# A change to a kernel

A Trainium2 kernel in raw Bass. Each change is traced through the code before it is run; then its result is given, and at the end why.

## The inputs

From the reference program:

~~~python
kernel_name = 'mk_seq_postln_d1_jaxref_r8_5776bb'
_drawn_inputs = setup_inputs
def setup_inputs(seed: int=0):
    np.random.seed(seed)
    _w = jnp.asarray
    def _L0_attn_setup():
        import jax, jax.numpy as jnp
        import numpy as np
        EMBED_DIM = 128
        VALUE_DIM = 256
        NUM_HEADS = 8
        KEY_DIM = EMBED_DIM // NUM_HEADS
        HEAD_DIM = VALUE_DIM // NUM_HEADS
        EPS = 1e-05
        B, S = (2, 256)
        def _xavier(k, shape, gain):
            a = gain * np.sqrt(6.0 / (shape[0] + shape[1]))
            return jax.random.uniform(k, shape, jnp.float32, -a, a)
        def _rel_pos(slen):
            lin = jnp.linspace(0.0, 1.0, KEY_DIM // 2)
            angle = jnp.repeat(1.0 / 10000.0 ** lin, 2)
            decay = jnp.log1p(-2.0 ** (-5.0 - jnp.arange(NUM_HEADS, dtype=jnp.float32)))
            idx = jnp.arange(slen, dtype=jnp.float32)
            sin = jnp.sin(idx[:, None] * angle[None, :])
            cos = jnp.cos(idx[:, None] * angle[None, :])
            diff = idx[:, None] - idx[None, :]
            m = jnp.where(diff[None] >= 0, jnp.exp(diff[None] * decay[:, None, None]), 0.0)
            m = m / jnp.sqrt(m.sum(-1, keepdims=True))
            return (sin, cos, m)
        def _rotate_every_two(x):
            x1 = x[..., ::2]
            x2 = x[..., 1::2]
            return jnp.stack((-x2, x1), axis=-1).reshape(x.shape)
        key = jax.random.key(seed)
        ks = jax.random.split(key, 6)
        g = 2.0 ** (-2.5)
        return {'x': jax.random.normal(ks[0], (B, S, EMBED_DIM), jnp.float32), 'wq': _xavier(ks[1], (EMBED_DIM, EMBED_DIM), g), 'wk': _xavier(ks[2], (EMBED_DIM, EMBED_DIM), g), 'wv': _xavier(ks[3], (EMBED_DIM, VALUE_DIM), g), 'wg': _xavier(ks[4], (EMBED_DIM, VALUE_DIM), g), 'wo': _xavier(ks[5], (VALUE_DIM, EMBED_DIM), 1.0)}
    _L0_attn_in = _L0_attn_setup()
    def _L0_ffn_setup():
        import jax, jax.numpy as jnp
        import numpy as np
        E = 8
        H = 128
        F = 128
        K = 2
        B, T = (2, 128)
        key = jax.random.key(seed)
        k1, k2, k3, k4 = jax.random.split(key, 4)
        return {'hidden_states': jax.random.normal(k1, (B, T, H), dtype=jnp.float32), 'router_weight': jax.random.normal(k2, (E, H), dtype=jnp.float32), 'gate_up_proj': jax.random.normal(k3, (E, 2 * F, H), dtype=jnp.float32), 'down_proj': jax.random.normal(k4, (E, H, F), dtype=jnp.float32)}
    _L0_ffn_in = _L0_ffn_setup()
    _d = {'L0_attn_x': _L0_attn_in['x'], 'L0_attn_wq': _L0_attn_in['wq'], 'L0_attn_wk': _L0_attn_in['wk'], 'L0_attn_wv': _L0_attn_in['wv'], 'L0_attn_wg': _L0_attn_in['wg'], 'L0_attn_wo': _L0_attn_in['wo'], 'L0_ffn_router_weight': _L0_ffn_in['router_weight'], 'L0_ffn_gate_up_proj': _L0_ffn_in['gate_up_proj'], 'L0_ffn_down_proj': _L0_ffn_in['down_proj']}
    _x0 = _d['L0_attn_x']
    _d['L0_attn_x'] = jax.random.normal(jax.random.fold_in(jax.random.key(seed), 1), (8, 1024, 128), dtype=_x0.dtype)
    del _x0
    return _d
def setup_inputs(seed=0):
    import zlib
    import numpy as np
    out = dict(_drawn_inputs(seed))
    spreads = {}
    factors = {}
    for name, (base, spread) in spreads.items():
        noise = np.random.default_rng([zlib.crc32(name.encode()), seed]).standard_normal(out[name].shape)
        drawn = base * np.exp(spread * noise) if base else spread * noise
        out[name] = jnp.asarray(drawn.astype(out[name].dtype))
    for name, factor in factors.items():
        out[name] = (out[name] * factor).astype(out[name].dtype)
    return out
~~~

## The kernel

This version passes the check below. Parts that the changes do not touch are left out, as marked.

~~~python
from contextlib import ExitStack
import numpy as np
import concourse.bass as bass
from concourse import mybir
F32 = mybir.dt.float32
F32R = mybir.dt.float32r
BF16 = mybir.dt.bfloat16
I32 = mybir.dt.int32
ALU = mybir.AluOpType
ACT = mybir.ActivationFunctionType
AX_X = mybir.AxisListType.X
ds = bass.ds
B, S, D = 8, 1024, 128
H, KD, HD = 8, 16, 32
V = H * HD
HA = HD + 1
E, F = 8, 128
P = 128
POS = S // P
PAIRS = POS // 2
NPAIR = B * PAIRS
GROUPS = NPAIR // 2
# ... lines 23 to 26 left out
NEWTON_LINKS = 2 + 3 * 3 + 1
LN_STATS, LN_COMBINE, LN_APPLY = 4, 6, 4
C_ID, C_TRI, C_DECAY = 0, 128, 256
C_GAMMA = C_DECAY + H * HA
# ... lines 31 to 38 stand in the diff
    decay = np.log1p(-2.0 ** (-5.0 - np.arange(H)))
    c[:, C_ID:C_ID + P] = np.eye(P)
    c[:, C_TRI:C_TRI + P] = t[:, None] <= t[None, :]
    head = t // KD
    block = (head[:, None] == np.arange(H)[None, :]) * np.exp(P * decay)[None, :]
    c[:, C_DECAY:C_GAMMA] = np.repeat(block, HA, axis=1)
    c[:, C_GAMMA] = np.exp(P * decay)[head]
    c[:, C_EVEN] = head % 2 == 0
    c[:, C_ODD] = head % 2 == 1
    i = np.arange(S)
# ... lines 49 to 59 stand in the diff
    sign = np.where(np.arange(KD) % 2 == 0, -1.0, 1.0)
    kscale = KD ** -0.5 * np.exp(-(i % P)[:, None] * decay)
    out = []
    for table in (np.cos(phase), np.sin(phase) * sign):
        q = np.tile(table, (1, H))
# ... lines 65 to 71 stand in the diff
    eng.wait_ge(sem, value)
def within(n, end):
    return not isinstance(n, int) or 0 <= n < end
class Chain:
    def __init__(self, eng, sem, base):
        self.eng, self.sem, self.base, self.n = eng, sem, base, 0
    def step(self, ins):
        self.n += 1
        ins.then_inc(self.sem, 1)
    def wait(self):
        wait(self.eng, self.sem, self.base + self.n)
    def __call__(self, ins):
        self.step(ins)
        self.wait()
# ... lines 86 to 97 left out
def layernorm_stats(dve, chain, rows, stats):
    for c, x in enumerate(rows):
        chain.step(dve.bn_stats(out=stats[:, c, :], in_=x))
def layernorm_combine(dve, chain, stats, mv, v, t):
    mean, half = mv[:, :, 0], mv[:, :, 1]
    chain.wait()
    chain.step(dve.scalar_tensor_tensor(out=v[:], in0=stats[:, :, 2], scalar=D * EPS, in1=stats[:, :, 5],
                                        op0=ALU.add, op1=ALU.add))
    chain.step(dve.tensor_tensor(mean, stats[:, :, 1], stats[:, :, 4], ALU.add))
    chain(dve.tensor_tensor(half, stats[:, :, 1], stats[:, :, 4], ALU.subtract))
    chain.step(dve.scalar_tensor_tensor(out=t[:], in0=half, scalar=0.25, in1=half, op0=ALU.mult, op1=ALU.mult))
    chain(dve.tensor_scalar(mean, mean, 0.5, None, ALU.mult))
    chain.step(dve.scalar_tensor_tensor(out=v[:], in0=v[:], scalar=1.0 / D, in1=t[:], op0=ALU.mult, op1=ALU.add))
def layernorm_apply(dve, chain, rows, mv, r, outs):
    for c, x in enumerate(rows):
        chain.step(dve.tensor_scalar(outs[c], x, mv[:, c, 0:1], r[:, c:c + 1], ALU.subtract, ALU.mult))
# ... lines 114 to 119 stand in the diff
        def _(sp):
            sp.dma_start(T["consts"][:], args["consts"]).then_inc(ld, 16)
            sp.dma_start(T["wall"][:], args["wall"]).then_inc(loads[0], 16)
            sp.dma_start(T["rw"][:], args["rw"]).then_inc(loads[1], 16)
# ... lines 124 to 129 stand in the diff
        @block.scalar
        def _(act):
            act.wait_ge(loads[0], 16)
# ... lines 133 to 144 stand in the diff
                dve.memset(T[n][:].bitcast(F32), 0.0).then_inc(done, 1)
            dve.wait_ge(loads[1], 16)
            dve.wait_ge(done, 2)
            dve.tensor_copy(T["rw_hi"][:, 0:E], T["rw"][:]).then_inc(done, 1)
            dve.wait_ge(done, 3)
            dve.tensor_tensor(T["rw_lo"][:, 0:E], T["rw"][:], T["rw_hi"][:, 0:E].bitcast(F32),
                              ALU.subtract).then_inc(done, 1)
# ... lines 152 to 159 stand in the diff
    ident = con[:, C_ID:C_ID + P]
    tri = con[:, C_TRI:C_TRI + P].rearrange("p (o i) -> p o i", o=1).broadcast_to([P, 4, P])
    par_mask = [con[:, C_EVEN:C_EVEN + 1], con[:, C_ODD:C_ODD + 1]]
    xT = [sb(f"xT{i}", [P, 2 * P], F32) for i in range(2)]
    xT_hi = [sb(f"xT_hi{i}", [P, 2 * P], F32R) for i in range(2)]
    xT_lo = [sb(f"xT_lo{i}", [P, 2 * P], F32R) for i in range(2)]
    x_tok = [sb(f"x_tok{i}", [P, 4, D], F32) for i in range(2)]
    rot_a, rot_b = sb("rot_a", [P, 4 * D], F32), sb("rot_b", [P, 4 * D], F32)
    qk_tok = [sb(f"qk_tok{i}", [P, 2, 2 * D], F32) for i in range(2)]
    v32, v_hi, v_lo = T["v32"], T["v_hi"], T["v_lo"]
    gate = [sb(f"gate{i}", [P, 4, V], F32) for i in range(2)]
# ... lines 171 to 174 left out
    k_lo = [sb(f"k_lo{i}", [P, 2, P], F32R) for i in range(2)]
    s32 = [sb(f"s32_{g}", [P, 4 * P], F32) for g in range(4)]
# ... lines 177 to 183 stand in the diff
    rms_v, rms_t = sb("rms_v", [P, 4 * H], F32), sb("rms_t", [P, 4 * H], F32)
    rms_r = sb("rms_r", [P, 4 * H], F32)
    gated = sb("gated", [P, 4, V], F32)
    gT = sb("gT", [P, 4, 2, P], F32)
# ... lines 188 to 194 stand in the diff
    xT_loaded = [sem(f"xT_loaded{i}") for i in range(2)]
    x_tok_loaded = [sem(f"x_tok_loaded{i}") for i in range(2)]
    xhi_done, xlo_done = sem("xhi_done"), sem("xlo_done")
    qk_proj, vg_proj = sem("qk_proj"), sem("vg_proj")
    rope_done, qktok_done, qkT_done = sem("rope_done"), sem("qktok_done"), sem("qkT_done")
    qkhi_done, qklo_done = sem("qkhi_done"), sem("qklo_done")
    v_done, vlo_done = sem("v_done"), sem("vlo_done")
    scores_done, s32_done = sem("scores_done"), sem("s32_done")
# ... lines 203 to 209 stand in the diff
    lgT_done, lgT_read, lg_done, lg_read = sem("lgT_done"), sem("lgT_read"), sem("lg_done"), sem("lg_read")
    ln_r_done = sem("ln_r_done")
    RMS_SUM = 3
    RMS_LINKS = RMS_SUM + NEWTON_LINKS
    LN_LINKS = 1 + LN_STATS + LN_COMBINE + LN_APPLY
    def steps(eng, body):
        for pp in range(-3, PAIRS):
            body(0, pp)
        for pp in range(PAIRS):
# ... lines 219 to 222 left out
        for pp in range(PAIRS):
            body(B - 1, pp)
        for pp in range(PAIRS + 1):
            body(B, pp)
    def tail(b, pp):
        g = 2 * b + pp // 2
        if pp % 2 == 0:
            return g - 1, g - 2, g - 3
        return g - 1, g - 2
    def kv_before(b, pp):
        return (POS - 1) * b + min(2 * max(pp, 0), POS - 1)
    with nc.Block() as block:
        @block.sync
        def _(sp):
            def body(b, pp):
                n = PAIRS * b + pp
                if within(n + 3, NPAIR):
                    j = (pp + 1) % 2
                    wait(sp, xhi_done, n + 2)
                    wait(sp, xlo_done, n + 2)
                    sp.dma_start(xT[j][:], args["xT"][:, ds((n + 3) * 2 * P, 2 * P)]).then_inc(xT_loaded[j], 16)
                if within(n, NPAIR) and pp % 2 == 1:
                    g = 2 * b + pp // 2
                    wait(sp, ln_chain, LN_LINKS * (g - 2) + 1)
# ... lines 247 to 251 left out
        def _(pe):
# ... lines 253 to 256 left out
            def project_vg(n, i, c):
                x = slice(c * P, (c + 1) * P)
                three_pass(ps_vg[:], xT_hi[i][:, x], xT_lo[i][:, x], T["wall_hi"][:, 2 * D:],
                           T["wall_lo"][:, 2 * D:]).then_inc(vg_proj, 1)
            def tail_part(b, pp, part):
                if pp % 2 == 0:
                    g = tail(b, pp)[2]
                    if part == 0 and within(g, GROUPS):
                        pe.wait_ge(lgT_read, g + 1)
                        for c in range(4):
                            mm = pe.transpose(ps_t[:, c * P:(c + 1) * P], lgT[:, c * P:(c + 1) * P], ident)
                        mm.then_inc(lg_done, 1)
                    return
                g = tail(b, pp)[0]
                if not within(g, GROUPS):
                    return
                if part == 0:
                    pe.wait_ge(gated_done, g + 1)
                    wait(pe, h1hi_done, g)
                    wait(pe, h1lo_done, g)
                else:
                    pe.wait_ge(gT_read, 2 * g + 1)
                for k in range(4):
                    mm = pe.transpose(ps_t[:, k * P:(k + 1) * P],
                                      gated[:, 2 * part + k // 2, (k % 2) * P:(k % 2 + 1) * P], ident)
                mm.then_inc(gT_done, 1)
            def project_out(b, pp):
                g = tail(b, pp)[0]
                if within(g, GROUPS):
                    pe.wait_ge(gT_read, 2 * g + 2)
                    for c in range(4):
                        for k in range(2):
                            mm = pe.matmul(ps_t[:, c * P:(c + 1) * P], gT[:, c, k, :], T["wo"][:, k * D:(k + 1) * D],
                                           start=(k == 0), stop=(k == 1))
                    mm.then_inc(wo_done, 1)
            def body(b, pp):
                n = PAIRS * b + pp
                i, j = pp % 2, (pp + 1) % 2
                main, front = within(n, NPAIR), within(n + 1, NPAIR)
                ahead = within(n + 2, NPAIR)
                def update(c):
                    pos = 2 * pp + c
# ... lines 299 to 305 stand in the diff
                    pe.wait_ge(vlo_done, m + 1)
                    wait(pe, osb_done, 2 * m)
                    for h in range(H):
                        if c == 0 and h % 2 == 0:
                            pe.wait_ge(shi_done, 4 * n + h // 2 + 1)
                            pe.wait_ge(slo_done, 4 * n + h // 2 + 1)
# ... lines 312 to 318 stand in the diff
                            pe.wait_ge(kv_read, (POS - 1) * b + 1)
                        else:
                            pe.wait_ge(state_done, (POS - 2) * b + pos - 1)
                        mm = pe.matmul(ps_o[:, 0:H * HA], q32[pp % PAIRS][:, c, :], state[pos % 2][:],
                                       start=False, stop=True, skip_group_check=True)
                    mm.then_inc(o_done, 1)
                def first_vg():
                    if ahead:
                        wait(pe, v_done, 6 * (n + 2))
# ... lines 328 to 336 stand in the diff
                    for c in range(2):
# ... lines 338 to 348 stand in the diff
                if ahead:
                    pe.wait_ge(xhi_done, n + 3)
                    pe.wait_ge(xlo_done, n + 3)
                    for c in range(2):
                        x = slice(c * P, (c + 1) * P)
# ... lines 354 to 359 stand in the diff
                        pe.wait_ge(h1hi_done, routed + 1)
                        pe.wait_ge(h1lo_done, routed + 1)
                        if within(summed, GROUPS):
                            pe.wait_ge(ln_chain, LN_LINKS * summed + 1)
                        at = ds(routed * GT, GT)
                        three_pass(ps_t[:], T["rw_hi"][:], T["rw_lo"][:], T["h1T_hi"][:, at],
                                   T["h1T_lo"][:, at]).then_inc(lgT_done, 1)
                else:
                    g = tail(b, pp)[1]
                    if within(g, GROUPS):
# ... lines 370 to 385 stand in the diff
                if ahead:
                    pe.wait_ge(qktok_done, n + 3)
                    for k in range(4):
                        mm = pe.transpose(ps_qk[:, k * P:(k + 1) * P],
# ... lines 390 to 414 stand in the diff
                g = tail(b, pp)[2 if pp % 2 == 0 else 0]
                if not within(g, GROUPS):
                    return
                if pp % 2 == 1:
                    if part == 0:
                        wait(act, wo_done, g)
                    act.wait_ge(gT_done, 2 * g + part + 1)
                    act.activation(gT[:, 2 * part:2 * part + 2, :, :],
                                   ps_t[:].rearrange("p (c k i) -> p c k i", c=2, k=2), ACT.Copy
                                   ).then_inc(gT_read, 1)
                elif part == 0:
                    act.wait_ge(lg_done, g + 1)
                    act.activation(T["logits"][:, ds(g * 4 * E, 4 * E)].rearrange("p (c e) -> p c e", e=E),
                                   ps_t[:].rearrange("p (c e) -> p c e", e=P)[:, :, 0:E], ACT.Copy).then_inc(lg_read, 1)
            def body(b, pp):
                n = PAIRS * b + pp
                i, j = pp % 2, (pp + 1) % 2
                main, front = within(n, NPAIR), within(n + 1, NPAIR)
                q = ps_qk[:, 0:2 * P].rearrange("p (c i) -> p c i", c=2)
                k = ps_qk[:, 2 * P:].rearrange("p (c i) -> p c i", c=2)
                def upper_scores(g):
                    if front:
                        wait(act, o_done, 2 * n)
                        act.wait_ge(s32_done, 4 * (n + 1) + g + 1)
                        act.activation(s_hi[j][g][:], s32[g][:], ACT.Copy).then_inc(shi_done, 1)
                def upper_qk():
                    if within(n + 2, NPAIR):
# ... lines 442 to 445 left out
                        act.activation(k_hi[i][:], k, ACT.Copy).then_inc(qkhi_done, 1)
                        act.activation(q32[(pp + 2) % PAIRS][:], q, ACT.Copy).then_inc(qkhi_done, 1)
                def read_o(c):
                    if not main:
                        return
                    m = 2 * n + c
                    act.wait_ge(o_done, m + 1)
                    o = ps_o[:, 0:H * HA].rearrange("p (h a) -> p h a", a=HA)
# ... lines 454 to 461 stand in the diff
                    wait(act, lg_done, g)
                    act.activation(lgT[:], ps_t[:], ACT.Copy).then_inc(lgT_read, 1)
# ... lines 464 to 491 stand in the diff
            def body(b, pp):
                n = PAIRS * b + pp
                i, j = pp % 2, (pp + 1) % 2
                main, front = within(n, NPAIR), within(n + 1, NPAIR)
                def lower_scores(g):
                    if front:
                        wait(pool, o_done, 2 * n)
# ... lines 499 to 515 stand in the diff
                    if within(summed, GROUPS):
# ... lines 517 to 533 stand in the diff
        @block.vector
        def _(dve):
            def body(b, pp):
                n = PAIRS * b + pp
                i, j = pp % 2, (pp + 1) % 2
                main, front = within(n, NPAIR), within(n + 1, NPAIR)
                even = pp % 2 == 0
                rooted, summed = (tail(b, pp)[0], tail(b, pp)[1]) if even else (-1, -1)
                gating, applied = (-1, -1) if even else tail(b, pp)
                newton = Chain(dve, rms_chain, RMS_LINKS * rooted + RMS_SUM)
                def newton_link():
# ... lines 545 to 551 stand in the diff
                rows = [resid[:, c, :] for c in range(4)]
                def product_read(c):
                    pos, m = 2 * pp + c, 2 * n + c
                    newton_link()
                    if pos < POS - 1:
                        dve.wait_ge(kv_done, (POS - 1) * b + pos + 1)
# ... lines 558 to 564 stand in the diff
                    pos, m = 2 * pp + c, 2 * n + c
                    newton_link()
                    if 0 < pos < POS - 1:
# ... lines 568 to 574 stand in the diff
                        newton_link()
                        dve.wait_ge(scores_done, 4 * (n + 1) + g + 1)
                        wait(dve, slo_done, 4 * n + g + 1)
# ... lines 578 to 591 stand in the diff
                    wait(dve, qktok_done, n + 2)
                    at = slice((pp + 2) % PAIRS * 4 * D, ((pp + 2) % PAIRS + 1) * 4 * D)
                    two = "p (d t) -> p d t"
                    dve.tensor_tensor(rot_a[:], ps_qk[:], T["cos"][:, at], ALU.mult).then_inc(rope_done, 1)
# ... lines 596 to 631 stand in the diff
                    q = ps_qk[:, 0:2 * P].rearrange("p (c i) -> p c i", c=2)
                    k = ps_qk[:, 2 * P:].rearrange("p (c i) -> p c i", c=2)
                    for par in range(2):
                        dve.scalar_tensor_tensor(out=q_lo[i][:, :, par, :], in0=q, scalar=par_mask[par],
                                                 in1=q_hi[i][:, :, par, :].bitcast(F32), op0=ALU.mult,
                                                 op1=ALU.subtract).then_inc(qklo_done, 1)
                        newton_link()
                    dve.tensor_tensor(k_lo[i][:], k, k_hi[i][:].bitcast(F32), ALU.subtract).then_inc(qklo_done, 1)
                if main:
                    state_update(1)
                    for c in range(2):
                        newton_link()
                        dve.wait_ge(osb_done, 2 * (2 * n + c + 1))
# ... lines 645 to 662 left out
def routing(nc, sb, ps, sem, args, T):
    W = NCH * E
    lg = T["logits"]
    con = T["consts"]
# ... lines 667 to 684 left out
    with nc.Block() as block:
        @block.sync
        def _(sp):
# ... lines 688 to 748 left out
def experts(nc, sb, ps, sem, args, T):
    con = T["consts"]
    ident = con[:, C_ID:C_ID + P]
# ... lines 752 to 759 left out
    ln_st, ln_mv = sb("ln2_st", [P, 4, 6], F32), sb("ln2_mv", [P, 4, 2], F32)
    ln_v, ln_t, ln_r = (sb(f"ln2_{c}", [P, 4], F32) for c in "vtr")
# ... lines 762 to 770 left out
    ln_chain, ln_r_done = sem("ln2_chain"), sem("ln2_r_done")
    stored = [sem(f"stored{i}") for i in range(2)]
    LN_LINKS = LN_STATS + LN_COMBINE + LN_APPLY
# ... lines 774 to 786 left out
    with nc.Block() as block:
# ... lines 788 to 872 left out
        def _(dve):
            def body(t, k):
# ... lines 875 to 895 left out
                rows = [z_tok[:, c * P:(c + 1) * P] for c in range(4)]
# ... lines 897 to 903 left out
                if k % E == 5 and within(done, GROUPS):
                    dve.wait_ge(ln_chain, LN_LINKS * done + LN_STATS + LN_COMBINE)
                    dve.wait_ge(ln_r_done, done + 1)
# ... lines 907 to 911 left out
        def _(sp):
            def store(g, i):
                sp.wait_ge(ln_chain, LN_LINKS * (g + 1))
# ... lines 915 to 919 left out
            for i in range(2):
                sp.wait_ge(stored[i], 16 * TURNS)
def build(nc, args):
    T = {}
    with ExitStack() as keep:
        def pool_of(stack):
            def sb(name, shape, dt):
                return stack.enter_context(nc.sbuf_tensor(name, shape, dt))
            def ps(name, shape):
                return stack.enter_context(nc.psum_tensor(name, shape, F32))
            return sb, ps
        def sem(name):
            return keep.enter_context(nc.semaphore(name))
        sb, _ = pool_of(keep)
        T["consts"] = sb("consts", [P, C_END], F32)
        T["sel"] = sb("sel", [2 * E, E * P], F32R)
# ... lines 936 to 939 left out
        with ExitStack() as own:
            sb, ps = pool_of(own)
            for n, w in (("wo", 2 * D), ("cos", POS * 2 * D), ("sin", POS * 2 * D)):
                T[n] = sb(n, [P, w], F32)
# ... lines 944 to 953 stand in the diff
        T["experts_hi"] = pool_of(keep)[0]("experts_hi", [P, E * 3 * F], F32R)
        T["experts_lo"] = pool_of(keep)[0]("experts_lo", [P, E * 3 * F], F32R)
        with ExitStack() as own:
            routing(nc, *pool_of(own), sem, args, T)
        with ExitStack() as own:
            experts(nc, *pool_of(own), sem, args, T)
# ... lines 960 to 966 stand in the diff
        "x": np.ascontiguousarray(x),
        "xT": np.ascontiguousarray(x.T),
        "wall": np.ascontiguousarray(np.concatenate([a["L0_attn_" + n] for n in ("wq", "wk", "wv", "wg")], axis=1)),
        "wo": np.ascontiguousarray(a["L0_attn_wo"].reshape(2, P, D).transpose(1, 0, 2).reshape(P, 2 * D)),
# ... lines 971 to 977 stand in the diff
            for n, v in arrays.items()}
    args["out"] = nc.dram_tensor("out_y", (B * S, D), F32, kind="ExternalOutput").ap()
    build(nc, args)
    r = run_bass_kernel_spmd(nc, [{f"in_{n}": v for n, v in arrays.items()}], core_ids=[0])
    return r.results[0]["out_y"].reshape(B, S, D)
~~~

## The check

Each version is built for the chip and then run in the instruction-level simulator with its race detector on. The run must end, and the outputs must be finite and agree with the reference within bounds. A version can fail by a data race, a semaphore race, a deadlock, NaN or inf, wrong values, a read of memory that it has not written, or a refusal by the build. The simulator fills memory that was never written with NaN and refuses most reads of bytes that still belong to an earlier tile.

## Change 1, to the kernel above

~~~diff
--- before.py
+++ after.py
@@ -31,8 +31,7 @@
 C_EVEN, C_ODD = C_GAMMA + 1, C_GAMMA + 2
 C_GUARD = C_ODD + 1
 C_IDX = C_GUARD + POS * H
-C_SEL = C_IDX + E
-C_END = C_SEL + E * P
+C_END = C_IDX + E
 def shape_constants():
     c = np.zeros((P, C_END), np.float32)
     t = np.arange(P)
@@ -49,11 +48,10 @@
     total = (1 - np.exp((i[:, None] + 1) * decay)) / (1 - np.exp(decay))
     guard = HD * EPS * total * np.exp(-2 * (i % P)[:, None] * decay)
     c[:, C_GUARD:C_IDX] = guard.reshape(POS, P, H).transpose(1, 0, 2).reshape(P, POS * H)
-    c[:, C_IDX:C_SEL] = E - np.arange(E)
-    sel = np.zeros((P, E, P))
+    c[:, C_IDX:] = E - np.arange(E)
+    sel = np.zeros((2 * E, E, P), np.float32)
     for e in range(E):
         sel[e, e] = sel[E + e, e] = 1
-    c[:, C_SEL:] = sel.reshape(P, E * P)
     at = np.arange(KD // 2, dtype=np.float32) * np.float32(1 / (KD // 2 - 1))
     angle = np.repeat((1 / 10000.0 ** at.astype(np.float64)).astype(np.float32), 2)
     phase = (i.astype(np.float32)[:, None] * angle[None, :]).astype(np.float64)
@@ -65,7 +63,7 @@
         k = (kscale[:, :, None] * table[:, None, :]).reshape(S, H * KD)
         both = np.concatenate([q, k], axis=1).reshape(POS, P, 2 * D)
         out.append(both.transpose(1, 0, 2).reshape(P, POS * 2 * D).astype(np.float32))
-    return c, out[0], out[1]
+    return c, out[0], out[1], sel.reshape(2 * E, E * P)
 def wait(eng, sem, value):
     if isinstance(value, int) and value <= 0:
         return
@@ -114,6 +112,7 @@
 def setup(nc, sb, sem, args, T):
     ld, done = sem("const_loaded"), sem("split_done")
     loads = [sem(f"weights_loaded{i}") for i in range(5)]
+    sel_loaded = sem("sel_loaded")
     part, ones = sem("hi_part_done"), sem("ones_done")
     with nc.Block() as block:
         @block.sync
@@ -124,6 +123,7 @@
             sp.dma_start(T["wo"][:], args["wo"]).then_inc(loads[2], 16)
             sp.dma_start(T["cos"][:], args["cos"]).then_inc(loads[3], 16)
             sp.dma_start(T["sin"][:], args["sin"]).then_inc(loads[4], 16)
+            sp.dma_start(T["sel_staging"][:], args["sel"]).then_inc(sel_loaded, 16)
             sp.wait_ge(ld, 16)
             for s in loads:
                 sp.wait_ge(s, 16)
@@ -133,12 +133,12 @@
             act.activation(T["wall_hi"][:], T["wall"][:], ACT.Copy).then_inc(part, 1)
         @block.gpsimd
         def _(pool):
-            for n in range(2):
+            for n in range(PAIRS):
                 pool.memset(T["v32"][n][:, :, :, HD:HA], 1.0).then_inc(ones, 1)
                 pool.memset(T["v_hi"][n][:, :, :, HD:HA], 1.0).then_inc(ones, 1)
                 pool.memset(T["v_lo"][n][:, :, :, HD:HA], 0.0).then_inc(ones, 1)
             pool.memset(T["minus_half"][:], -0.5).then_inc(ones, 1)
-            pool.wait_ge(ones, 7)
+            pool.wait_ge(ones, 3 * PAIRS + 1)
         @block.vector
         def _(dve):
             for n in ("rw_hi", "rw_lo"):
@@ -152,8 +152,8 @@
             dve.wait_ge(part, 1)
             dve.tensor_tensor(T["wall_lo"][:], T["wall"][:], T["wall_hi"][:].bitcast(F32),
                               ALU.subtract).then_inc(done, 1)
-            dve.wait_ge(ld, 16)
-            dve.tensor_copy(T["sel"][:], T["consts"][0:2 * E, C_SEL:]).then_inc(done, 1)
+            dve.wait_ge(sel_loaded, 16)
+            dve.tensor_copy(T["sel"][:], T["sel_staging"][:]).then_inc(done, 1)
             dve.wait_ge(done, 6)
 def attention(nc, st, sb, ps, sem, args, T):
     con = T["consts"]
@@ -177,7 +177,7 @@
     s_hi = [[sb(f"s_hi{i}_{g}", [P, 4 * P], BF16) for g in range(4)] for i in range(2)]
     s_lo = [[sb(f"s_lo{i}_{g}", [P, 4 * P], BF16) for g in range(4)] for i in range(2)]
     state = [sb(f"state{i}", [P, H * HA], F32) for i in range(2)]
-    kv_masked = sb("kv_masked", [P, H * HA], F32)
+    kv_masked = [sb(f"kv_masked{i}", [P, H * HA], F32) for i in range(2)]
     o_sb = [sb(f"o_sb{i}", [P, 4, H, HA], F32) for i in range(2)]
     o_sq = [sb(f"o_sq{i}", [P, H, HD], F32) for i in range(2)]
     o_ms = [sb(f"o_ms{i}", [P, 4, H], F32) for i in range(2)]
@@ -188,7 +188,6 @@
     resid = sb("resid", [P, 4, D], F32)
     ln_st, ln_mv = sb("ln_st", [P, 4, 6], F32), sb("ln_mv", [P, 4, 2], F32)
     ln_v, ln_t, ln_r = (sb(f"ln_{c}", [P, 4], F32) for c in "vtr")
-    h1 = sb("h1", [P, 4, D], F32)
     lgT = sb("lgT", [P, GT], F32)
     ps_s = [ps(f"ps_s{g}", [P, 4 * P]) for g in range(4)]
     ps_o, ps_vg, ps_qk, ps_t = ps("ps_o", [P, 4 * P]), ps("ps_vg", [P, 4 * P]), ps("ps_qk", [P, 4 * P]), ps("ps_t", [P, 4 * P])
@@ -203,7 +202,7 @@
     shi_done, slo_done = sem("shi_done"), sem("slo_done")
     kv_done, kv_read, state_done = sem("kv_done"), sem("kv_read"), sem("state_done")
     o_done, osb_done, ms_done = sem("o_done"), sem("osb_done"), sem("ms_done")
-    rms_chain, gate_done, gated_done = sem("rms_chain"), sem("gate_done"), sem("gated_done")
+    rms_chain, go_done, gated_done = sem("rms_chain"), sem("go_done"), sem("gated_done")
     gT_done, gT_read, wo_done = sem("gT_done"), sem("gT_read"), sem("wo_done")
     ln_chain, h1T_done = sem("ln_chain"), sem("h1T_done")
     h1hi_done, h1lo_done = sem("h1hi_done"), sem("h1lo_done")
@@ -299,7 +298,7 @@
                     if pos < POS - 1:
                         wait(pe, kv_read, (POS - 1) * b + pos)
                         pe.matmul(ps_vg[:, 0:H * HA], qk_tok[i][:, c, D:2 * D],
-                                  v32[i][:, c, :, :].rearrange("p h a -> p (h a)"),
+                                  v32[pp % PAIRS][:, c, :, :].rearrange("p h a -> p (h a)"),
                                   start=True, stop=True).then_inc(kv_done, 1)
                 def values(c):
                     pos, m = 2 * pp + c, 2 * n + c
@@ -312,7 +311,7 @@
                         cols = slice((2 * c + h % 2) * P, (2 * c + h % 2 + 1) * P)
                         o = ps_o[:, h * HA:(h + 1) * HA]
                         for k, (s, v) in enumerate(((s_hi, v_hi), (s_hi, v_lo), (s_lo, v_hi))):
-                            mm = pe.matmul(o, s[i][h // 2][:, cols], v[i][:, c, h, :], start=(h == 0 and k == 0),
+                            mm = pe.matmul(o, s[i][h // 2][:, cols], v[pp % PAIRS][:, c, h, :], start=(h == 0 and k == 0),
                                            stop=(pos == 0), skip_group_check=True)
                     if pos:
                         if pos == 1:
@@ -328,9 +327,9 @@
                         wait(pe, kv_read, kv_before(b, pp + 1))
                         project_vg(n + 2, i, 0)
                 def second_vg():
-                    if front:
-                        pe.wait_ge(v_done, 6 * (n + 1) + 3)
-                        project_vg(n + 1, j, 1)
+                    if ahead:
+                        pe.wait_ge(v_done, 6 * (n + 2) + 3)
+                        project_vg(n + 2, i, 1)
                 def scores(g):
                     wait(pe, s32_done, 4 * n + g + 1)
                     rows = slice(32 * g, 32 * g + 32)
@@ -338,11 +337,11 @@
                         mm = three_pass(ps_s[g][:, c * 2 * P:(c + 1) * 2 * P], k_hi[j][rows, c, :],
                                         k_lo[j][rows, c, :], q_hi[j][rows, c, :, :], q_lo[j][rows, c, :, :])
                     mm.then_inc(scores_done, 1)
-                second_vg()
                 if front and main:
                     pe.wait_ge(v_done, 6 * (n + 2))
                 if main:
                     update(0)
+                    update(1)
                 if front:
                     pe.wait_ge(qkhi_done, 4 * (n + 2))
                     pe.wait_ge(qklo_done, 3 * (n + 2))
@@ -354,6 +353,10 @@
                         mm = three_pass(ps_qk[:, c * 2 * D:(c + 1) * 2 * D], xT_hi[i][:, x], xT_lo[i][:, x],
                                         T["wall_hi"][:, 0:2 * D], T["wall_lo"][:, 0:2 * D])
                     mm.then_inc(qk_proj, 1)
+                first_vg()
+                if front:
+                    scores(0)
+                    scores(1)
                 if pp % 2 == 0:
                     _, summed, routed = tail(b, pp)
                     if within(routed, GROUPS):
@@ -370,16 +373,9 @@
                         pe.wait_ge(ln_chain, LN_LINKS * (g + 1))
                         wait(pe, lg_read, g)
                         for c in range(4):
-                            mm = pe.transpose(ps_t[:, c * P:(c + 1) * P], h1[:, c, :], ident)
+                            mm = pe.transpose(ps_t[:, c * P:(c + 1) * P], resid[:, c, :], ident)
                         mm.then_inc(h1T_done, 1)
-                if main:
-                    update(1)
-                if front:
-                    scores(0)
-                    scores(1)
-                if main:
-                    values(0)
-                tail_part(b, pp, 0)
+                second_vg()
                 if front:
                     scores(2)
                     scores(3)
@@ -390,25 +386,27 @@
                                           qk_tok[i][:, k % 2, (k // 2) * D:(k // 2 + 1) * D], ident)
                     mm.then_inc(qkT_done, 1)
                 if main:
+                    values(0)
+                tail_part(b, pp, 0)
+                if main:
                     values(1)
                 if pp % 2 == 1:
                     tail_part(b, pp, 1)
-                first_vg()
-                if pp % 2 == 1:
                     project_out(b, pp)
             steps(pe, body)
         @block.scalar
         def _(act):
             def read_vg(b, pp, c):
-                n, i = PAIRS * b + pp, pp % 2
+                n, i, own = PAIRS * b + pp, pp % 2, pp % PAIRS
                 act.wait_ge(vg_proj, 2 * n + c + 1)
                 if c == 0:
-                    wait(act, o_done, 2 * (n - 1))
-                    wait(act, vlo_done, 2 * (n - 1))
+                    wait(act, o_done, 2 * (n - 3))
+                    wait(act, vlo_done, 2 * (n - 3))
                 v = ps_vg[:, 0:V].rearrange("p (h d) -> p h d", d=HD)
-                act.activation(v32[i][:, c, :, 0:HD], v, ACT.Copy).then_inc(v_done, 1)
-                act.activation(v_hi[i][:, c, :, 0:HD], v, ACT.Copy).then_inc(v_done, 1)
-                wait(act, gate_done, 2 * b + pp // 2 - 1)
+                act.activation(v32[own][:, c, :, 0:HD], v, ACT.Copy).then_inc(v_done, 1)
+                act.activation(v_hi[own][:, c, :, 0:HD], v, ACT.Copy).then_inc(v_done, 1)
+                if c == 0:
+                    wait(act, go_done, n - 3)
                 act.activation(gate[pp // 2 % 2][:, 2 * i + c, :], ps_vg[:, V:2 * V], ACT.Silu
                                ).then_inc(v_done, 1)
             def tail_part(b, pp, part):
@@ -454,8 +452,14 @@
                     act.activation(o_sb[pp // 2 % 2][:, 2 * i + c, :, :], o, ACT.Copy).then_inc(osb_done, 1)
                     wait(act, ms_done, m - 1)
                     act.activation(o_sq[c][:], o[:, :, 0:HD], ACT.Square).then_inc(osb_done, 1)
-                if front:
-                    read_vg(b, pp + 1, 1)
+                if within(n + 3, NPAIR):
+                    act.wait_ge(xT_loaded[j], 16 * (2 * b + (pp + 3) // 2 + 1))
+                    wait(act, vg_proj, 2 * (n + 2))
+                    wait(act, xlo_done, n + 2)
+                    act.activation(xT_hi[j][:], xT[j][:], ACT.Copy).then_inc(xhi_done, 1)
+                if within(n + 2, NPAIR):
+                    read_vg(b, pp + 2, 0)
+                upper_scores(0)
                 g = tail(b, pp)[2 if pp % 2 == 0 else 1]
                 if pp % 2 == 0 and within(g, GROUPS):
                     act.wait_ge(lgT_done, g + 1)
@@ -464,28 +468,23 @@
                 if pp % 2 == 1 and within(g, GROUPS):
                     act.wait_ge(h1T_done, g + 1)
                     act.activation(T["h1T_hi"][:, ds(g * GT, GT)], ps_t[:], ACT.Copy).then_inc(h1hi_done, 1)
-                if within(n + 3, NPAIR):
-                    act.wait_ge(xT_loaded[j], 16 * (2 * b + (pp + 3) // 2 + 1))
-                    wait(act, vg_proj, 2 * (n + 2))
-                    wait(act, xlo_done, n + 2)
-                    act.activation(xT_hi[j][:], xT[j][:], ACT.Copy).then_inc(xhi_done, 1)
-                if main and pp % 2 == 0:
-                    wait(act, gated_done, 2 * b + pp // 2 - 1)
-                upper_scores(0)
-                read_o(0)
-                tail_part(b, pp, 0)
+                if within(n + 2, NPAIR):
+                    read_vg(b, pp + 2, 1)
                 upper_scores(1)
                 upper_scores(2)
                 upper_qk()
+                if main and pp % 2 == 0:
+                    wait(act, gated_done, 2 * b + pp // 2 - 1)
+                read_o(0)
+                upper_scores(3)
+                tail_part(b, pp, 0)
                 read_o(1)
                 tail_part(b, pp, 1)
-                upper_scores(3)
-                if within(n + 2, NPAIR):
-                    read_vg(b, pp + 2, 0)
             steps(act, body)
         @block.gpsimd
         def _(pool):
             def v_lower(n, j, c):
+                j = j % PAIRS
                 pool.wait_ge(v_done, 6 * (n + 1) + 3 * c + 2)
                 pool.tensor_tensor(v_lo[j][:, c, :, 0:HD], v32[j][:, c, :, 0:HD], v_hi[j][:, c, :, 0:HD],
                                    ALU.subtract).then_inc(vlo_done, 1)
@@ -499,17 +498,20 @@
                         pool.wait_ge(shi_done, 4 * (n + 1) + g + 1)
                         pool.tensor_tensor(s_lo[j][g][:], s32[g][:], s_hi[j][g][:], ALU.subtract).then_inc(slo_done, 1)
                 if front:
-                    v_lower(n, j, 0)
-                    v_lower(n, j, 1)
+                    v_lower(n, pp + 1, 0)
+                    v_lower(n, pp + 1, 1)
+                if within(n - 1, NPAIR):
+                    pool.wait_ge(osb_done, 4 * n)
+                    pool.wait_ge(v_done, 6 * n)
+                    o = o_sb[(pp - 1) // 2 % 2][:, 2 * j:2 * j + 2, :, 0:HD]
+                    by_head = "p c (h d) -> p c h d"
+                    pool.tensor_tensor(o, gate[(pp - 1) // 2 % 2][:, 2 * j:2 * j + 2, :].rearrange(by_head, d=HD), o,
+                                       ALU.mult).then_inc(go_done, 1)
                 if within(n + 2, NPAIR):
                     pool.wait_ge(rope_done, 2 * (n + 3))
                     wait(pool, kv_done, kv_before(b, pp + 1))
                     pool.tensor_tensor(qk_tok[i][:].rearrange("p c d -> p (c d)"), rot_a[:], rot_b[:], ALU.add
                                        ).then_inc(qktok_done, 1)
-                if within(n + 3, NPAIR):
-                    pool.wait_ge(xhi_done, n + 4)
-                    pool.tensor_tensor(xT_lo[j][:], xT[j][:], xT_hi[j][:].bitcast(F32), ALU.subtract
-                                       ).then_inc(xlo_done, 1)
                 lower_scores(0)
                 if pp % 2 == 0:
                     summed = tail(b, pp)[1]
@@ -517,17 +519,10 @@
                         pool.wait_ge(ln_chain, LN_LINKS * (summed + 1) - LN_APPLY)
                         pool.tensor_tensor(ln_r[:], ln_v[:], T["minus_half"][:], ALU.pow).then_inc(ln_r_done, 1)
                 lower_scores(1)
-                if pp % 2 == 0:
-                    g = tail(b, pp)[0]
-                    if within(g, GROUPS):
-                        pool.wait_ge(rms_chain, RMS_LINKS * (g + 1))
-                        pool.wait_ge(v_done, 6 * 2 * (g + 1))
-                        wait(pool, gT_done, 2 * g)
-                        r = rms_r[:].rearrange("p (h o) -> p h o", o=1).broadcast_to([P, 4 * H, HD])
-                        by_head = "p c (h d) -> p (c h) d"
-                        pool.tensor_tensor(gated[:].rearrange(by_head, d=HD),
-                                           gate[(pp // 2 - 1) % 2][:].rearrange(by_head, d=HD), r, ALU.mult
-                                           ).then_inc(gate_done, 1)
+                if within(n + 3, NPAIR):
+                    pool.wait_ge(xhi_done, n + 4)
+                    pool.tensor_tensor(xT_lo[j][:], xT[j][:], xT_hi[j][:].bitcast(F32), ALU.subtract
+                                       ).then_inc(xlo_done, 1)
                 lower_scores(2)
                 lower_scores(3)
             steps(pool, body)
@@ -545,7 +540,7 @@
                     if not within(rooted, GROUPS) or newton.n == NEWTON_LINKS:
                         return
                     if newton.n == 1:
-                        wait(dve, gate_done, rooted)
+                        wait(dve, gated_done, rooted)
                     newton.wait()
                     newton.step(newton_rsqrt(dve, newton.n, rms_v[:], rms_r[:], rms_t[:], float(HD) ** 0.5))
                 newton_link()
@@ -558,7 +553,7 @@
                         if pos == 0:
                             wait(dve, o_done, m)
                         wait(dve, state_done, (POS - 2) * b + max(pos - 1, 0))
-                        out = state[1] if pos == 0 else kv_masked
+                        out = state[1] if pos == 0 else kv_masked[c]
                         dve.tensor_tensor(out[:], ps_vg[:, 0:H * HA], con[:, C_DECAY:C_GAMMA], ALU.mult
                                           ).then_inc(kv_read, 1)
                 def state_update(c):
@@ -568,7 +563,7 @@
                         dve.wait_ge(kv_read, (POS - 1) * b + pos + 1)
                         wait(dve, o_done, m)
                         dve.scalar_tensor_tensor(out=state[(pos + 1) % 2][:], in0=state[pos % 2][:],
-                                                 scalar=con[:, C_GAMMA:C_GAMMA + 1], in1=kv_masked[:],
+                                                 scalar=con[:, C_GAMMA:C_GAMMA + 1], in1=kv_masked[c][:],
                                                  op0=ALU.mult, op1=ALU.add).then_inc(state_done, 1)
                 def causal(g):
                     if front:
@@ -578,14 +573,9 @@
                         dve.tensor_tensor(s32[g][:].rearrange("p (r i) -> p r i", i=P),
                                           ps_s[g][:].rearrange("p (r i) -> p r i", i=P), tri, ALU.mult
                                           ).then_inc(s32_done, 1)
-                if within(applied, GROUPS):
-                    ln = Chain(dve, ln_chain, LN_LINKS * (applied + 1) - LN_APPLY)
-                    ln.wait()
-                    dve.wait_ge(ln_r_done, applied + 1)
-                    wait(dve, h1T_done, applied)
-                    layernorm_apply(dve, ln, rows, ln_mv, ln_r, [h1[:, c, :] for c in range(4)])
                 if main:
                     product_read(0)
+                    product_read(1)
                     state_update(0)
                 if within(n + 2, NPAIR):
                     dve.wait_ge(qk_proj, n + 3)
@@ -596,36 +586,44 @@
                     newton_link()
                     dve.tensor_tensor(rot_b[:].rearrange(two, t=2), ps_qk[:].rearrange(two, t=2)[:, :, ::-1],
                                       T["sin"][:, at].rearrange(two, t=2), ALU.mult).then_inc(rope_done, 1)
+                if within(summed, GROUPS):
+                    ln = Chain(dve, ln_chain, LN_LINKS * summed)
+                    ln.wait()
+                    wait(dve, h1T_done, summed)
+                    dve.wait_ge(wo_done, summed + 1)
+                    dve.wait_ge(x_tok_loaded[pp // 2 % 2], 16 * (b + pp // 2 // 2))
+                    ln.step(dve.tensor_tensor(resid[:].rearrange("p c d -> p (c d)"), ps_t[:],
+                                              x_tok[pp // 2 % 2][:].rearrange("p c d -> p (c d)"), ALU.add))
+                if within(applied, GROUPS):
+                    ln = Chain(dve, ln_chain, LN_LINKS * (applied + 1) - LN_APPLY)
+                    ln.wait()
+                    dve.wait_ge(ln_r_done, applied + 1)
+                    layernorm_apply(dve, ln, rows, ln_mv, ln_r, rows)
+                causal(0)
+                causal(1)
+                if within(summed, GROUPS):
+                    ln = Chain(dve, ln_chain, LN_LINKS * summed + 1)
+                    ln.wait()
+                    layernorm_stats(dve, ln, rows, ln_st)
+                if within(summed, GROUPS):
+                    wait(dve, ln_r_done, summed)
+                    layernorm_combine(dve, Chain(dve, ln_chain, LN_LINKS * summed + 1 + LN_STATS), ln_st, ln_mv,
+                                      ln_v, ln_t)
                 if within(applied, GROUPS):
                     dve.wait_ge(h1hi_done, applied + 1)
                     at = ds(applied * GT, GT)
                     dve.tensor_tensor(T["h1T_lo"][:, at], ps_t[:], T["h1T_hi"][:, at].bitcast(F32), ALU.subtract
                                       ).then_inc(h1lo_done, 1)
-                if within(summed, GROUPS):
-                    ln = Chain(dve, ln_chain, LN_LINKS * summed)
-                    ln.wait()
-                    dve.wait_ge(wo_done, summed + 1)
-                    dve.wait_ge(x_tok_loaded[pp // 2 % 2], 16 * (b + pp // 2 // 2))
-                    ln.step(dve.tensor_tensor(resid[:].rearrange("p c d -> p (c d)"), ps_t[:],
-                                              x_tok[pp // 2 % 2][:].rearrange("p c d -> p (c d)"), ALU.add))
-                    newton_link()
-                    ln.wait()
-                    layernorm_stats(dve, ln, rows, ln_st)
-                if within(gating, GROUPS):
-                    dve.wait_ge(gate_done, gating + 1)
-                    gv = gated[:].rearrange("p c (h d) -> p c h d", d=HD)
-                    dve.tensor_tensor(gv, o_sb[(pp // 2 - 1) % 2][:, :, :, 0:HD], gv, ALU.mult
-                                      ).then_inc(gated_done, 1)
-                causal(0)
-                causal(1)
-                if main:
-                    product_read(1)
                 causal(2)
                 causal(3)
-                if within(summed, GROUPS):
-                    wait(dve, ln_r_done, summed)
-                    layernorm_combine(dve, Chain(dve, ln_chain, LN_LINKS * summed + 1 + LN_STATS), ln_st, ln_mv,
-                                      ln_v, ln_t)
+                if within(gating, GROUPS):
+                    dve.wait_ge(rms_chain, RMS_LINKS * (gating + 1))
+                    dve.wait_ge(go_done, 2 * (gating + 1))
+                    wait(dve, gT_done, 2 * gating)
+                    r = rms_r[:].rearrange("p (h o) -> p h o", o=1).broadcast_to([P, 4 * H, HD])
+                    dve.tensor_tensor(gated[:].rearrange("p c (h d) -> p (c h) d", d=HD),
+                                      o_sb[(pp // 2 - 1) % 2][:, :, :, 0:HD].rearrange("p c h d -> p (c h) d"), r,
+                                      ALU.mult).then_inc(gated_done, 1)
                 newton_link()
                 if within(n + 2, NPAIR):
                     dve.wait_ge(qkhi_done, 4 * (n + 3))
@@ -944,10 +942,11 @@
             T["wall_hi"], T["wall_lo"] = (sb(n, [P, 2 * D + 2 * V], F32R) for n in ("wall_hi", "wall_lo"))
             T["rw_hi"], T["rw_lo"] = (sb(n, [P, P], F32R) for n in ("rw_hi", "rw_lo"))
             for n, dt in (("v32", F32), ("v_hi", BF16), ("v_lo", BF16)):
-                T[n] = [sb(f"{n}_{i}", [P, 2, H, HA], dt) for i in range(2)]
+                T[n] = [sb(f"{n}_{i}", [P, 2, H, HA], dt) for i in range(PAIRS)]
             with ExitStack() as staging:
                 T["wall"] = pool_of(staging)[0]("wall", [P, 2 * D + 2 * V], F32)
                 T["rw"] = pool_of(staging)[0]("rw", [P, E], F32)
+                T["sel_staging"] = pool_of(staging)[0]("sel_staging", [2 * E, E * P], F32)
                 setup(nc, sb, sem, args, T)
             attention(nc, own, sb, ps, sem, args, T)
         T["wT"] = pool_of(keep)[0]("wT", [2 * E, B * S], F32R)
@@ -960,7 +959,7 @@
 def kernel(**inputs):
     import concourse.bacc as bacc
     from concourse.bass_utils import run_bass_kernel_spmd
-    consts, cos, sin = shape_constants()
+    consts, cos, sin, sel = shape_constants()
     a = {k: np.asarray(v) for k, v in inputs.items()}
     x = a["L0_attn_x"].reshape(B * S, D)
     arrays = {
@@ -971,7 +970,7 @@
         "rw": np.ascontiguousarray(a["L0_ffn_router_weight"].T),
         "gu": np.ascontiguousarray(a["L0_ffn_gate_up_proj"].transpose(2, 0, 1).reshape(D, E * 2 * F)),
         "dp": np.ascontiguousarray(a["L0_ffn_down_proj"].transpose(2, 0, 1).reshape(F, E * D)),
-        "consts": consts, "cos": cos, "sin": sin,
+        "consts": consts, "cos": cos, "sin": sin, "sel": sel,
     }
     nc = bacc.Bacc("TRN2", target_bir_lowering=False, num_devices=1)
     args = {n: nc.dram_tensor(f"in_{n}", v.shape, mybir.dt.from_np(v.dtype), kind="ExternalInput").ap()
~~~

### Trace

1. The diff, hunk by hunk.
- Constants: `C_SEL` goes, `C_END = C_IDX + E`; `sel` becomes its own array of shape (16, 1024).
- `setup`: new semaphore `sel_loaded`, a DMA into `sel_staging`, memsets over `range(PAIRS)`, `pool.wait_ge(ones, 3 * PAIRS + 1)`, `sel` copied from the staging tile.
- Buffers: `kv_masked` becomes two tiles, `h1` goes, `v32`, `v_hi` and `v_lo` become four each.
- Semaphores: `gate_done` replaced by `go_done`.
- PE: `v[pp % PAIRS]`; `update(0)` and `update(1)` adjacent; both vg projections now for n+2; the transpose reads `resid`; scores, values and tail are reordered.
- ACT: `read_vg` goes to slot `own`, waits move to n-3, work is reordered.
- Pool: in-place gate product on `o_sb`; the old gate-times-r block is removed; `xT_lo` moves later.
- DVE: `product_read(0)`, `product_read(1)`, `state_update(0)` in that order; `kv_masked[c]`; layernorm in place in `resid`; gating multiplies by r.
- `build` and `kernel`: four v slots, the staging tile, the `sel` argument.

2. `sel`. The DMA writes `sel_staging`, shape [16, 1024], and increments `sel_loaded` by 16. DVE does `dve.wait_ge(sel_loaded, 16)` before `tensor_copy(T["sel"][:], T["sel_staging"][:])`. The Trainium skill's DMA page says that the full 16 means all data has landed. Both tiles start at partition 0, with equal shapes. The SP block no longer needs to wait for it because DVE does, and `dve.wait_ge(done, 6)` waits for the copy. Closed.

3. Ones columns. PAIRS is 4, so three memsets four times plus `minus_half` make 13, and `3 * PAIRS + 1` is 13. All four slots get column HD filled. Closed.

4. v slots. Pair n lives in slot `pp % 4`. `read_vg` for pair n waits `o_done >= 2 * (n - 3)`, which is completion of values for pairs up to n-4, the previous user of the slot. `vlo_done` at 2(n-3) says the same for Pool's reads of v32 and v_hi. PE's `update` also reads v32: its `kv_done` precedes `values` on PE, whose matmuls complete in program order. Pool's `v_lower(n, pp + 1, c)` reduces j mod 4, matching pair n+1. Closed.

5. ps_vg. On PE at pair n: `update(0)`, `update(1)`, then `first_vg` for n+2. `first_vg` waits `v_done` at 6(n+2) and `kv_read` at `kv_before(b, pp + 1)`. At b=0, pp=0 this is min(2, 7) = 2, both product reads. `second_vg` waits `v_done` at 6(n+2)+3, all three ACT reads of chunk 0. `update(0)` is preceded by `pe.wait_ge(v_done, 6 * (n + 2))` when front and main hold. Does `update(1)` overwrite an unread product? `wait(pe, kv_read, (POS - 1) * b + pos)` with pos = 2pp+1 requires `product_read(0)` to have finished. Closed on the PE side, and it makes PE depend on DVE reading chunk 0 before chunk 1, which the DVE order allows.

6. The DVE side of the recurrence. `product_read(c)` for pos < 7 executes, in order:
`dve.wait_ge(kv_done, (POS - 1) * b + pos + 1)`,
`wait(dve, state_done, (POS - 2) * b + max(pos - 1, 0))`,
then the write of `state[1]` or `kv_masked[c]` with `kv_read` +1.
`state_update(c)` for 0 < pos < 7 waits `kv_read` at 7b+pos+1 and increments `state_done`. With POS 8 that is positions 1 to 6, six per batch, matching `(POS - 2) * b`. After `state_update` of position p, `state_done` is 6b+p. PE's `pe.wait_ge(state_done, (POS - 2) * b + pos - 1)` fits the same count.

Is the unchanged wait in `product_read` still compatible with the new order? By hand for b=0:
- pp=-3 to -1: `main` is false, so nothing runs.
- pp=0: `product_read(0)`, pos 0, waits `state_done >= 0`, which `wait` skips; `kv_read` 1. `product_read(1)`, pos 1, waits max(0, 0) = 0, skipped; `kv_read` 2. `state_update(0)`, pos 0, does nothing. Later `state_update(1)`, pos 1, makes `state_done` 1.
- pp=1: `product_read(0)`, pos 2, waits `state_done >= 1`, met; `kv_read` 3. `product_read(1)`, pos 3, waits `state_done >= 2`. The increment to 2 comes from `state_update(0)` at pos 2, which is the next statement after `product_read(1)` on the same DVE queue.

7. Can anything else raise `state_done` to 2? The only printed increment is `.then_inc(state_done, 1)` in `state_update`, and its count fits six per batch exactly. `newton_link()` calls inside `product_read` touch `rms_chain` only. The call sites are printed: under `if main:`, `product_read(0)`, `product_read(1)`, `state_update(0)`, and `state_update(1)` much later. In the earlier order `state_update(0)` stood before `product_read(1)`, so the wait was met; it protected the single `kv_masked` buffer. With two buffers the hazard needs only position pos-2, but the value still asks for pos-1. The wait belongs to the stream of the engine that would satisfy it. The Trainium skill's PSUM page describes the VectorE queue as strict FIFO, so the later update cannot overtake. DVE stops at pp=1 of the first batch on every schedule.

8. Do the earlier trips stop or race first? At pp=-2, PE projects pair 0: `xhi_done` 1 comes from ACT at pp=-3 and `xlo_done` 1 from Pool at pp=-3. `first_vg` and `second_vg` project both chunks, with ACT's `read_vg(b, 0, 0)` in between. At pp=-1, ACT's xT_hi waits `vg_proj >= 2`, produced at pp=-2. Pool's `qk_tok` add waits `rope_done`, which DVE issues before its causal work. At pp=0, `update(1)` waits `kv_read >= 1`, given by `product_read(0)`. These trips proceed.

9. The gate path. Pool's product for pair n-1 waits `osb_done` 4n and `v_done` 6n, so both o_sb copies and both silu writes are finished. The gate slot is reused four pairs later under `go_done >= n - 3`, covering pair n-4. `o_sb` column HD is outside the Pool write `0:HD`. DVE's gating waits `go_done >= 2(gating+1)`, two pairs per group, and `gT_done` at 2·gating before overwriting `gated`. Closed.

10. `resid` in place of `h1`. The next residual write waits `wait(dve, h1T_done, summed)`, so PE has read the previous group. The apply reads and writes the same rows elementwise, with one operand per instruction covering the same region, after the `ln_chain` wait. Closed on the printed lines.

11. Space. The four v slots add 8448 bytes per partition and `kv_masked` 1056; `consts` loses 4096 and `h1` 2048, a net 3360 in attention. The full total cannot be formed from the printed lines.

12. Weighing. The one certain fault is the DVE self-wait on `state_done >= 2` at b=0, pp=1, met on every schedule. The other engines then starve on `kv_read` and `state_done`. No race shows in the trips before it. The forecast is a deadlock.

Verdict before the run: it deadlocks (chance of passing: 3 in 100).

### Result

The version deadlocked.

~~~text
DeadlockException: Deadlock detected!
simulate(): machine quiescent with 44 timeline(s) still parked — deadlock:
  core 0 I-134: parked on SemWait { wait: SyncWait { sync_type: semaphore, id: 115, ant_name: Some("xlo_done"), wait_mode: sem_ge_imm, wait_value: Some(5), wait_reg: None }, receive_overhead_ns: 0 }
  core 0 I-2745: parked on SemWait { wait: SyncWait { sync_type: semaphore, id: 117, ant_name: Some("vg_proj"), wait_mode: sem_ge_imm, wait_value: Some(7), wait_reg: None }, receive_overhead_ns: 8 }
  core 0 I-3599: parked on SemWait { wait: SyncWait { sync_type: semaphore, id: 118, ant_name: Some("rope_done"), wait_mode: sem_ge_imm, wait_value: Some(8), wait_reg: None }, receive_overhead_ns: 8 }
  core 0 I-4130: parked on SemWait { wait: SyncWait { sync_type: semaphore, id: 131, ant_name: Some("state_done"), wait_mode: sem_ge_imm, wait_value: Some(2), wait_reg: None }, receive_overhead_ns: 7 }
  core 0 I-449: parked on SemWait { wait: SyncWait { sync_type: semaphore, id: 130, ant_name: Some("kv_read"), wait_mode: sem_ge_imm, wait_value: Some(4), wait_reg: None }, receive_overhead_ns: 29 }
[cut]
~~~

## Trying a fix

Step 7 found it: I-4130, parked on `state_done` 2, is `product_read(1)` at b=0, pp=1. Two `kv_masked` buffers need only the update of pos-2. The stronger wait also ordered each `state_update` after its predecessor's `state` write, so that wait moves into `state_update`.

~~~diff
--- before.py
+++ after.py
@@ -553,5 +553,5 @@
                         if pos == 0:
                             wait(dve, o_done, m)
-                        wait(dve, state_done, (POS - 2) * b + max(pos - 1, 0))
+                        wait(dve, state_done, (POS - 2) * b + max(pos - 2, 0))
                         out = state[1] if pos == 0 else kv_masked[c]
                         dve.tensor_tensor(out[:], ps_vg[:, 0:H * HA], con[:, C_DECAY:C_GAMMA], ALU.mult
@@ -561,4 +561,5 @@
                     newton_link()
                     if 0 < pos < POS - 1:
+                        wait(dve, state_done, (POS - 2) * b + pos - 1)
                         dve.wait_ge(kv_read, (POS - 1) * b + pos + 1)
                         wait(dve, o_done, m)
~~~

At pos 3, `product_read` now asks for count 1, which pair 0 supplied. The buffer's last reader is still covered, across batches too. The new wait asks for 6b+pos-1, always supplied by an update earlier in the DVE queue, and from pos 2 on orders the `state` read after its write. The remaining risk is a fault in the reordered trips that the deadlock hid, likely around the removed `newton_link()` or left-out lines; the printed counts show none. Chance of passing: 84 in 100.

The patched version passed the check.

The run confirms that lowering the `product_read` wait ends the deadlock; the patched version was not run on a chip. It cures the fault and gives up no part of the change. Where `within(n + 2, NPAIR)` holds, `qkhi_done` already orders `state_update(1)`. The forecast's "always supplied by an update" is false at b=0, pos 1: the count is 0, and `wait` skips it.

## Why change 1 failed

The rule comes from the code: an engine's in-order stream cannot pass a wait whose only increment lies later in that stream. In the passing kernel `state_update(0)` stood before `product_read(1)`, and the one `kv_masked` needed pos-1. A chip would hang as well (not run): the Trainium skill's PSUM page calls VectorE's queue strict FIFO.

The trace in hindsight. The forecast was right, by the real cause. Steps 6 and 7 decided it. Recounted and correct: 13 memset increments, six `state_done` per batch, `kv_before` 2 at pp=0, 4n and 6n for the gate product, and 8448 + 1056 - 4096 - 2048 = 3360 bytes. One sentence of step 12 is wrong: it has the other engines starve on `kv_read` and `state_done`, but in the lines shown only PE parks on `kv_read` and none of the others on `state_done`; ACT, Pool and SP park on `vg_proj`, `rope_done` and `xlo_done`. Step 7's words that the `newton_link()` calls in `product_read` "touch `rms_chain` only" hold for increments but not for waits: the link at `newton.n == 1` also waits on `gated_done`. The forecast does not turn on it, since no group is rooted at pp=0 of the first batch, and pp=1 is odd.

The result confirms that pp=0 proceeds, as step 8 held. Step 11 left the space total open because lines are left out; the version was simulated, so the build did not refuse it. The slot reuse in step 4, the gate reuse and the gating in step 9, and step 10 lie beyond the stop (Pool's gate product of pair 0 stands before its parked wait at n=1, so it was reached); the patched version keeps those lines, and its pass supports them in the simulator only.

To carry over. When a buffer is doubled and its calls are regrouped on one engine, recompute each reuse wait for the new distance. Where only that same engine makes the increment a wait needs, check that it is issued earlier in the engine's own in-order queue.
